# Ordering of the score matmuls against the mask-and-max reads in the attention phase, where two query blocks share a PSUM bank

A Trainium2 kernel in raw Bass, reviewed for correctness before it was run.

## The reference

~~~python
import numpy as np
import jax
import jax.numpy as jnp
def _softmax(x, axis=-1):
    return jax.nn.softmax(x, axis=axis)
def _gelu(x):
    return jax.nn.gelu(x, approximate=True)
def _silu(x):
    return jax.nn.silu(x)
def _sigmoid(x):
    return jax.nn.sigmoid(x)
def _layernorm(x, axis=-1, eps=1e-05):
    m = jnp.mean(x, axis=axis, keepdims=True)
    v = jnp.var(x, axis=axis, keepdims=True)
    return (x - m) / jnp.sqrt(v + eps)
def _scatter_add(tgt, idx, src, axis=0):
    return tgt.at[idx].add(src)
def _segment_sum(src, seg, n):
    return jax.ops.segment_sum(src, seg, n)
kernel_name = 'mk_seq_postln_d1_jaxref_r8_41ce86'
def setup_inputs(seed: int=0):
    np.random.seed(seed)
    _w = jnp.asarray
    def _L0_attn_setup():
        import jax, jax.numpy as jnp
        import numpy as np
        HEADS = 16
        DIM_HEAD = 64
        B, T, C = (4, 256, 128)
        def apply_rope(x):
            d = x.shape[-1]
            seq_len = x.shape[1]
            inv_freq = 1.0 / 10000.0 ** (jnp.arange(0, d, 2, dtype=jnp.float32) / d)
            pos = jnp.arange(seq_len, dtype=jnp.float32)
            ang = pos[:, None] * inv_freq[None, :]
            sin = jnp.sin(ang)[None]
            cos = jnp.cos(ang)[None]
            x1, x2 = (x[..., 0::2], x[..., 1::2])
            rot = jnp.stack([x1 * cos - x2 * sin, x1 * sin + x2 * cos], axis=-1)
            return rot.reshape(x.shape)
        key = jax.random.key(seed)
        ks = jax.random.split(key, 6)
        inner = HEADS * DIM_HEAD
        w = 0.02
        return {'x': jax.random.normal(ks[0], (B, T, C), dtype=jnp.float32), 'Wq': jax.random.normal(ks[1], (C, inner), dtype=jnp.float32) * w, 'Wk': jax.random.normal(ks[2], (C, inner), dtype=jnp.float32) * w, 'Wv': jax.random.normal(ks[3], (C, inner), dtype=jnp.float32) * w, 'Wo': jax.random.normal(ks[4], (inner, C), dtype=jnp.float32) * w, 'bo': jnp.zeros((C,), dtype=jnp.float32)}
    _L0_attn_in = _L0_attn_setup()
    def _L0_ffn_setup():
        import jax, jax.numpy as jnp
        import numpy as np
        B, S, H, E, K, I = (4, 256, 128, 8, 2, 512)
        GATE_EPS = 1e-06
        LN_EPS = 1e-05
        key = jax.random.key(seed)
        k0, k1, k2, k3 = jax.random.split(key, 4)
        x = jax.random.normal(k0, (B, S, H), jnp.float32)
        gate_w = jax.random.normal(k1, (E, H), jnp.float32) * np.float32(np.sqrt(2.0 / (H + E)))
        expert_bias = jnp.zeros((E,), jnp.float32)
        w_up = jax.random.normal(k2, (E, I, H), jnp.float32) * np.float32(np.sqrt(2.0 / (H + I)))
        w_down = jax.random.normal(k3, (E, H, I), jnp.float32) * np.float32(np.sqrt(2.0 / (H + I)))
        return {'x': x, 'gate_w': gate_w, 'expert_bias': expert_bias, 'w_up': w_up, 'w_down': w_down}
    _L0_ffn_in = _L0_ffn_setup()
    _d = {'L0_attn_x': _L0_attn_in['x'], 'L0_attn_Wq': _L0_attn_in['Wq'], 'L0_attn_Wk': _L0_attn_in['Wk'], 'L0_attn_Wv': _L0_attn_in['Wv'], 'L0_attn_Wo': _L0_attn_in['Wo'], 'L0_attn_bo': _L0_attn_in['bo'], 'L0_ffn_gate_w': _L0_ffn_in['gate_w'], 'L0_ffn_expert_bias': _L0_ffn_in['expert_bias'], 'L0_ffn_w_up': _L0_ffn_in['w_up'], 'L0_ffn_w_down': _L0_ffn_in['w_down']}
    _x0 = _d['L0_attn_x']
    _d['L0_attn_x'] = jax.random.normal(jax.random.fold_in(jax.random.key(seed), 1), (8, 512, 128), dtype=_x0.dtype)
    del _x0
    return _d
def reference(L0_attn_x, L0_attn_Wq, L0_attn_Wk, L0_attn_Wv, L0_attn_Wo, L0_attn_bo, L0_ffn_gate_w, L0_ffn_expert_bias, L0_ffn_w_up, L0_ffn_w_down):
    def _L0_attn_ref(x, Wq, Wk, Wv, Wo, bo):
        import jax, jax.numpy as jnp
        import numpy as np
        HEADS = 16
        DIM_HEAD = 64
        B, T, C = (4, 256, 128)
        def apply_rope(x):
            d = x.shape[-1]
            seq_len = x.shape[1]
            inv_freq = 1.0 / 10000.0 ** (jnp.arange(0, d, 2, dtype=jnp.float32) / d)
            pos = jnp.arange(seq_len, dtype=jnp.float32)
            ang = pos[:, None] * inv_freq[None, :]
            sin = jnp.sin(ang)[None]
            cos = jnp.cos(ang)[None]
            x1, x2 = (x[..., 0::2], x[..., 1::2])
            rot = jnp.stack([x1 * cos - x2 * sin, x1 * sin + x2 * cos], axis=-1)
            return rot.reshape(x.shape)
        b, t, c = x.shape
        h, d = (HEADS, DIM_HEAD)
        scale = d ** (-0.5)
        def split_heads(z):
            return z.reshape(b, t, h, d).transpose(0, 2, 1, 3).reshape(b * h, t, d)
        q = split_heads(x @ Wq)
        k = split_heads(x @ Wk)
        v = split_heads(x @ Wv)
        q = apply_rope(q)
        k = apply_rope(k)
        sim = jnp.einsum('bid,bjd->bij', q, k) * scale
        causal = jnp.tril(jnp.ones((t, t), dtype=bool))
        sim = jnp.where(causal[None], sim, -jnp.inf)
        attn = jax.nn.softmax(sim, axis=-1)
        out = jnp.einsum('bij,bjd->bid', attn, v)
        out = out.reshape(b, h, t, d).transpose(0, 2, 1, 3).reshape(b, t, h * d)
        return out @ Wo + bo
    def _L0_ffn_ref(x, gate_w, expert_bias, w_up, w_down):
        import jax, jax.numpy as jnp
        import numpy as np
        B, S, H, E, K, I = (4, 256, 128, 8, 2, 512)
        GATE_EPS = 1e-06
        LN_EPS = 1e-05
        logits = jnp.einsum('bsh,eh->bse', x, gate_w) + expert_bias
        weights = jax.nn.softmax(logits, axis=-1)
        top_w, top_i = jax.lax.top_k(weights, K)
        top_w = top_w / (jnp.sum(top_w, axis=-1, keepdims=True) + GATE_EPS)
        sparse_w = jnp.sum(jax.nn.one_hot(top_i, E, dtype=weights.dtype) * top_w[..., None], axis=-2)
        out = jnp.zeros_like(x)
        for e in range(E):
            h = jax.nn.gelu(jnp.einsum('bsh,ih->bsi', x, w_up[e]), approximate=False)
            y = jnp.einsum('bsi,hi->bsh', h, w_down[e])
            out = out + sparse_w[..., e:e + 1] * y
        mu = jnp.mean(out, axis=-1, keepdims=True)
        var = jnp.mean(jnp.square(out - mu), axis=-1, keepdims=True)
        out = (out - mu) * jax.lax.rsqrt(var + LN_EPS)
        return out + x
    x = L0_attn_x
    x = _layernorm(x + _L0_attn_ref(x, L0_attn_Wq, L0_attn_Wk, L0_attn_Wv, L0_attn_Wo, L0_attn_bo), axis=-1)
    x = _layernorm(x + _L0_ffn_ref(x, L0_ffn_gate_w, L0_ffn_expert_bias, L0_ffn_w_up, L0_ffn_w_down), axis=-1)
    return x
_drawn_inputs = setup_inputs
def setup_inputs(seed=0):
    import zlib
    import numpy as np
    out = dict(_drawn_inputs(seed))
    spreads = {'L0_attn_bo': (0.0, 0.1), 'L0_ffn_expert_bias': (0.0, 0.1)}
    factors = {'L0_attn_Wq': 8.0, 'L0_attn_Wk': 8.0}
    for name, (base, spread) in spreads.items():
        noise = np.random.default_rng([zlib.crc32(name.encode()), seed]).standard_normal(out[name].shape)
        drawn = base * np.exp(spread * noise) if base else spread * noise
        out[name] = jnp.asarray(drawn.astype(out[name].dtype))
    for name, factor in factors.items():
        out[name] = (out[name] * factor).astype(out[name].dtype)
    return out
~~~

## The kernel before

This version failed with a data race:

~~~text
PsumBankConflict: PSUM bank conflict (core 0): DVE READ(SB2) and the earlier PE WRITE(SB2) both use PSUM bank 2, partitions 0-31, and nothing orders them: the earlier instruction is PE instruction #17 and engine DVE is only synchronized with PE instructions through #15. Two engines may not access one 2048-byte PSUM bank within the same 32-partition quadrant at the same time, reads included and whether or not their bytes overlap (here partitions 0-127 on PE and 0-127 on DVE): the bank is one single-ported RAM per partition and the hardware does not arbitrate. On trn2 the NEFF runs to completion and NRT reports TRAINIUM_NC_ERROR_TYPE_PSUM_COLLISION (NRT_EXEC_COMPLETED_WITH_ERR, code 1004), a colliding read can return corrupted data and a colliding Activation or DVE write is mostly dropped; measured for every pairing of a PE write, an Activation read or write and a DVE read or write in one block, clean across quadrants and across banks. Order the two with a semaphore wait, or put them on different banks. (neuron-cc's scheduler fences such pairs, in a pass concourse does not run; Tile serializes the accesses to each PSUM bank.)
Prior Instruction I-1973 :  PE Matmult out=[dt.float32@SB2_set+384:[[512, 128], [1, 128]]] in=[dt.float32@kT0_set:[[512, 64], [1, 128]], dt.float32@qT0_set:[[512, 64], [1, 128]]] start_tensor_calc=True stop_tensor_calc=True tile_size=(64, 128) tile_position=(0, 0)  update:S[scored]++1
[cut]
~~~

Parts that the change does not touch are left out, as marked.

~~~python
import concourse.bass as bass
from concourse import mybir
from contextlib import ExitStack
F32 = mybir.dt.float32
F32R = mybir.dt.float32r
ALU = mybir.AluOpType
ACT = mybir.ActivationFunctionType
AX = mybir.AxisListType
P = 128
B, T, C = 8, 512, 128
D = 64
HEADS = 16
PAIRS = HEADS // 2
E, I = 8, 512
QB = T // P
NT = B * QB
IB = I // P
UNITS = B * PAIRS
BLK = 2 * QB
ORDER = [(0, 3), (1, 3), (0, 2), (1, 2), (0, 0), (1, 0), (0, 1), (1, 1)]
GROUPS = [[3], [2, 0], [1]]
FIRST_OF = [0, 2, 6]
DONE_BY = [2, 6, 8]
ROOT_AT = (1, 7)
VS = 4
K = 2
TILES = (B * T * K + E * (P - 1)) // P + 1
TILES += -TILES % 4
REGION = B * T + P
SPARE = E * REGION
Y0 = TILES * P
ROW = C + 2
XT = 4
LN_EPS = 1e-5
VAR, X1, LOGITS_READ, SHIFTED, CHOSEN, RANKS_READ, SLOTS, ROUTE = 3, 5, 6, 8, 23, 26, 34, 34
POOL_SET = 13
MAGIC = 1.5 * 2.0 ** 23
I32 = mybir.dt.int32
GATE_EPS = 1e-6
NEG = -3.0e38
HUGE = 3.0e38
def build_block(nc, xT_h, x_h, wqk_h, wv_h, wo_h, bo_h, cos_h, sin_h, gate_h, ebias_h, wup_h, wdown_h, xrows, yrows, out_h):
    ctx = ExitStack()
    with ctx:
        def sb(name, shape, dtype=F32):
            return ctx.enter_context(nc.sbuf_tensor(name, shape, dtype))
        def ps(name, shape=(P, 512)):
            return ctx.enter_context(nc.psum_tensor(name, list(shape), F32))
        def sem(name):
            return ctx.enter_context(nc.semaphore(name))
# ... lines 51 to 76 left out
        V = [sb(f"V{i}", [P, QB, P]) for i in range(VS)]
        PT = [sb(f"PT{i}", [P, 2, QB, T]) for i in range(2)]
        OT = [sb(f"OT{i}", [P, T]) for i in range(2)]
        Sm_of = {3: sb("Sm3", [P, 2, T]), 2: sb("Sm2", [P, 2, 3 * P]), 0: sb("Sm0", [P, 2, P]), 1: sb("Sm1", [P, 2, 2 * P])}
        Sm = [Sm_of[qb][:, h, :] for h, qb in ORDER]
        Pr_all = sb("Pr_all", [P, BLK, T])
        Pr = [Pr_all[:, i, :] for i in range(BLK)]
        q_cos, q_rot, k_cos, k_rot = (sb(n, [P, T]) for n in ("q_cos", "q_rot", "k_cos", "k_rot"))
        nmax = sb("nmax", [P, BLK])
        rsum = [sb(f"rsum{i}", [P, BLK]) for i in range(2)]
        rinv = sb("rinv", [P, BLK])
        y_half = [sb(f"y_half{i}", [P, QB, C]) for i in range(2)]
        st = sb("st", [P, QB, 6])
# ... lines 90 to 126 left out
        SB = [ps(f"SB{i}") for i in range(4)]
        TB = ps("TB", (P, 2, 512))
        AB = ps("AB")
        OB = ps("OB")
        XB, HB, FB = [AB, SB[3]], SB[0:2], [OB, SB[2]]
# ... lines 132 to 142 left out
        q_ready, k_ready, v_ready = sem("q_ready"), sem("k_ready"), sem("v_ready")
        scored = sem("scored")
        maxed = sem("maxed")
        exped = sem("exped")
# ... lines 147 to 211 left out
        def norm_order(delay):
            pairs = [((0, k), (1, k - 1)) if delay == 1 else ((1, k - 2), (0, k)) for k in range(B + 2)]
            return [(n, b) for pair in pairs for n, b in pair if 0 <= b < B]
        def gathered(n, b):
# ... lines 216 to 269 left out
        def _(pool):
# ... lines 271 to 291 left out
            def rotate_q(u, p):
                pool.wait_ge(q_read, u + 1)
                nc.gpsimd.tensor_tensor(q_rot[:, :], q_rot[:, :], sin_t[:, :], ALU.mult).then_inc(q_mul, 1)
                wait(pool, scored, BLK * (u - 1))
                pool.wait_ge(q_mul, u + 1)
                nc.gpsimd.tensor_tensor(qT[p][:, :], q_cos[:, :], q_rot[:, :], ALU.add).then_inc(q_ready, 1)
            def rotate_k(u, p):
                pool.wait_ge(k_read, u + 1)
                nc.gpsimd.tensor_tensor(k_rot[:, :], k_rot[:, :], sin_t[:, :], ALU.mult).then_inc(k_mul, 1)
                wait(pool, scored, BLK * (u - 1))
                pool.wait_ge(k_mul, u + 1)
                nc.gpsimd.tensor_tensor(kT[p][:, :], k_cos[:, :], k_rot[:, :], ALU.add).then_inc(k_ready, 1)
# ... lines 304 to 378 left out
        def _(pe):
# ... lines 380 to 387 left out
            def project_q(u, n, batch):
# ... lines 389 to 394 left out
                if isinstance(u, int) and u == 1:
                    pe.wait_ge(q_read, 1)
                else:
                    wait(pe, v_ready, u)
                project(AB, n, 0, batch).then_inc(q_proj, 1)
# ... lines 400 to 403 left out
            def project_v(u, n, batch, bank=AB):
# ... lines 405 to 413 left out
                last.then_inc(v_proj, 1)
            def score(u, p, group):
                for i, qb in enumerate(GROUPS[group]):
                    at = 3 * P * i
                    for h in range(2):
                        half = slice(D * h, D * h + D)
                        nc.tensor.matmul(SB[2 * (group % 2) + h][:, at:at + (qb + 1) * P], qT[p][half, qb * P:qb * P + P],
                                         kT[p][half, 0:(qb + 1) * P], start=True, stop=True).then_inc(scored, 1)
            def transpose(u, p, group):
                pe.wait_ge(exped, BLK * u + DONE_BY[group])
                wait(pe, pt_ready, 3 * u + group)
                for i, qb in enumerate(GROUPS[group]):
                    for h in range(2):
                        j = ORDER.index((h, qb))
# ... lines 428 to 467 left out
            def attention(u, p, n, batch, first, last):
                route = n is not None and not (isinstance(batch, int) and batch == 0)
                if first:
# ... lines 471 to 474 left out
                    pe.wait_ge(pool_set, POOL_SET)
                following = ((n + 1) % PAIRS, batch + 1 if n == PAIRS - 1 else batch)
                second = ((n + 2) % PAIRS, batch + 1 if n >= PAIRS - 2 else batch)
                pe.wait_ge(q_ready, u + 1)
                pe.wait_ge(k_ready, u + 1)
                wait(pe, maxed, BLK * u)
                score(u, p, 0)
                if route and n == 3:
# ... lines 483 to 501 left out
                if first:
                    pe.wait_ge(k_read, 1)
                    pe.wait_ge(v_ready, 1)
                else:
                    wait(pe, y_read, 2 * (u - 1))
                score(u, p, 1)
                pe.wait_ge(maxed, BLK * u + DONE_BY[0])
                score(u, p, 2)
                if not (last_batch(batch) and n >= PAIRS - 2):
                    project_q(u + 2, *second)
                transpose(u, p, 0)
                if not first:
                    pe.wait_ge(maxed, BLK * u + DONE_BY[1])
                    project_out(u - 1, 1 - p)
            attention_units(attention)
            u = UNITS - 1
            for group in (1, 2):
                transpose(u, 1, group)
            attend(u, 1, PAIRS - 1)
            project_out(u, 1)
            transpose_x1(B - 1, UNITS)
            logits(B - 1)
            pe.wait_ge(routed, ROUTE * (B - 1) + LOGITS_READ)
            rank(B - 1, UNITS)
            def transpose_x(t, s):
                p = s % 2
                pe.wait_ge(xt_in[s], 16 * (t // XT + 1))
                nc.tensor.transpose(XB[p][:, 0:P], xt[s][:, 0:C], ident[:, :]).then_inc(x_tr, 1)
            def up(t, s):
                p = s % 2
                pe.wait_ge(w_ready, t + 1)
                pe.wait_ge(xT_ready, t + 1)
                for ib in range(IB):
                    last = nc.tensor.matmul(HB[p][:, ib * P:ib * P + P], w_tile[p][:, ib * P:ib * P + P], xT[p][:, :],
                                            start=True, stop=True)
                last.then_inc(up_done, 1)
            def down(t, s, e):
                p = s % 2
                pe.wait_ge(gelu_done, t + 1)
                wait(pe, y_ready, t - 1)
                for ib in range(IB):
                    last = nc.tensor.matmul(FB[p][:, 0:C], hT[p][:, ib * P:ib * P + P],
                                            wdown[:, bass.ds(e * IB + ib, 1), :].rearrange("p a c -> p (a c)"),
                                            start=(ib == 0), stop=(ib == IB - 1))
                last.then_inc(down_done, 1)
            def expert(t):
                return pe.value_load(tile_expert[0:1, bass.ds(t, 1)], min_val=0, max_val=E - 1)
            def ffn(t, s, first, last):
                if first:
                    pe.wait_ge(tables_ready, 1)
                    pe.wait_ge(w_in, 32)
                    pe.wait_ge(routed, ROUTE * B)
                    pe.wait_ge(y_added, UNITS)
                    pe.wait_ge(v_ready, UNITS)
                    transpose_x(0, 0)
                e = None if first else expert(t - 1)
                if not last:
                    transpose_x(t + 1, (s + 1) % XT)
                up(t, s)
                if not first:
                    down(t - 1, (s - 1) % XT, e)
            tiles(pe, ffn)
            down(TILES - 1, XT - 1, expert(TILES - 1))
        @block.scalar
        def _(act):
            def copy_v(u, n, bank=AB):
                act.wait_ge(v_proj, u + 1)
                wait(act, pv_done, u - VS + 1)
                nc.scalar.activation(V[n % VS][:, :, :], bank[:, :].rearrange("k (b f) -> k b f", b=QB), ACT.Copy).then_inc(v_ready, 1)
            def exp(u, p, j):
                g, (h, qb) = BLK * u + j, ORDER[j]
                group = [qb in members for members in GROUPS].index(True)
                act.wait_ge(maxed, g + 1)
                if j == FIRST_OF[group]:
                    wait(act, transposed, 3 * (u - 1) + group + 1)
                if j == 0:
                    wait(act, inverted, u - 1)
                n = (qb + 1) * P
                nc.scalar.activation(Pr[j][:, 0:n], Sm[j], ACT.Exp, bias=nmax[:, j:j + 1], scale=-1.0,
                                     accum_out=rsum[p][:, h * QB + qb:h * QB + qb + 1]).then_inc(exped, 1)
            def copy_pt(u, p, group):
                act.wait_ge(transposed, 3 * u + group + 1)
                if group == 0:
                    wait(act, pv_done, u - 1)
                for i, qb in enumerate(GROUPS[group]):
                    at = 3 * P * i
                    last = nc.scalar.activation(PT[p][:, :, 0:qb + 1, qb * P:qb * P + P],
                                                TB[:, :, at:at + (qb + 1) * P].rearrange("k h (b q) -> k h b q", q=P),
                                                ACT.Copy)
                last.then_inc(pt_ready, 1)
            def copy_o(u, p):
                act.wait_ge(pv_done, u + 1)
                wait(act, y_done, u - 1)
                nc.scalar.activation(OT[p][:, :], OB[:, :], ACT.Copy).then_inc(o_ready, 1)
            def root(b):
                act.wait_ge(eps_set, 1)
                act.wait_ge(routed, ROUTE * b + VAR)
                nc.scalar.activation(sd[:, :], mv[:, :, 1], ACT.Sqrt, bias=eps_t[:, 0:1]).then_inc(sd_ready, 1)
            def copy_x1T(b):
                act.wait_ge(x1_tr, b + 1)
                nc.scalar.activation(x1T[:, :], OB[:, :], ACT.Copy).then_inc(x1T_ready, 1)
            def copy_rows(b):
                act.wait_ge(routed, ROUTE * b + X1)
                nc.scalar.activation(pay[:, :, 1, 0:C], pay[:, :, 0, 0:C], ACT.Copy).then_inc(pay_ready, 1)
                nc.scalar.activation(x_acc[:, bass.ds(b * QB, QB), :], pay[:, :, 0, 0:C], ACT.Copy).then_inc(x1_kept, 1)
            def exp_logits(b):
                act.wait_ge(routed, ROUTE * b + SHIFTED)
                nc.scalar.activation(wt[:, :, :], lg[:, :, :], ACT.Exp).then_inc(gate_exp, 1)
            def attention(u, p, n, batch, first, last):
                route = n is not None and not (isinstance(batch, int) and batch == 0)
                if first:
                    copy_v(0, 0, SB[3])
                else:
                    copy_pt(u - 1, 1 - p, 1)
                exp(u, p, 0)
                if route and n == 3:
                    copy_x1T(batch - 1)
                if n == PAIRS - 2 and not last_batch(batch):
                    act.wait_ge(x_next_in, 16 * (batch + 1))
                    act.wait_ge(k_proj, u + 2)
                    nc.scalar.activation(x_hi[:, :], x_next[:, :], ACT.Copy).then_inc(x_high, 1)
                if not first:
                    copy_pt(u - 1, 1 - p, 2)
                exp(u, p, 1)
                if not last:
                    copy_v(u + 1, n + 1)
                if n == PAIRS - 2 and not last_batch(batch):
                    act.wait_ge(v_proj, u + 2)
                    nc.scalar.activation(x_cur[:, :], x_next[:, :], ACT.Copy).then_inc(x_moved, 1)
                if not first:
                    copy_o(u - 1, 1 - p)
                if route and n == 3:
                    copy_rows(batch - 1)
                for j in range(2, BLK):
                    exp(u, p, j)
                    if j == 3:
                        copy_pt(u, p, 0)
                    if route and (n, j) == ROOT_AT:
                        root(batch - 1)
                    if route and (n, j) == (3, 6):
                        exp_logits(batch - 1)
            attention_units(attention)
            u = UNITS - 1
            for group in (1, 2):
                copy_pt(u, 1, group)
            copy_o(u, 1)
            nc.scalar.activation(warm[:, :], eps_t[:, :], ACT.Sqrt)
            root(B - 1)
            copy_x1T(B - 1)
            exp_logits(B - 1)
            copy_rows(B - 1)
            nc.scalar.activation(warm[:, :], eps_t[:, :], ACT.Gelu)
            def copy_xT(t, s):
                act.wait_ge(x_tr, t + 1)
                nc.scalar.activation(xT[s % 2][:, :], XB[s % 2][:, 0:P], ACT.Copy).then_inc(xT_ready, 1)
            def ffn(t, s, first, last):
                if first:
                    copy_xT(0, 0)
                if not last:
                    copy_xT(t + 1, s + 1)
                act.wait_ge(up_done, t + 1)
                nc.scalar.activation(hT[s % 2][:, :], HB[s % 2][:, :], ACT.Gelu).then_inc(gelu_done, 1)
            tiles(act, ffn)
            def root2_of(n, b):
                of = slice(QB * b, QB * b + QB)
                act.wait_ge(var2, gathered(n, b))
                nc.scalar.activation(sd2[:, n, of], mv2[:, n, of, 1], ACT.Sqrt, bias=eps_t[:, 0:1]).then_inc(root2, 1)
            def norm2_of(n, b):
                act.wait_ge(factors_ready, scaled(n, b))
                for i in range(QB * b, QB * b + QB - n):
                    last = nc.scalar.activation(f_acc[:, i, :], f_acc[:, i, :], ACT.Identity,
                                                bias=shift2[:, n, i:i + 1], scale=rstd2[:, n, i:i + 1])
                last.then_inc(normed2, 1)
            for k in range(B + 2):
                if k < B:
                    root2_of(0, k)
                if k >= 2:
                    norm2_of(1, k - 2)
                if k < B:
                    norm2_of(0, k)
                if 1 <= k <= B:
                    root2_of(1, k - 1)
        @block.vector
        def _(dve):
            steps = [0]
            def done(ins):
                steps[0] += 1
                ins.then_inc(chain, 1)
                dve.wait_ge(chain, steps[0])
            swap = [i ^ 1 for i in range(32)]
            def rope_q(u):
                dve.wait_ge(q_proj, u + 1)
                wait(dve, q_ready, u)
                nc.vector.tensor_tensor(q_cos[:, :], AB[:, :], cos_t[:, :], ALU.mult)
                nc.vector.stream_shuffle(q_rot[:, :], AB[:, :], swap).then_inc(q_read, 1)
            def rope_k(u):
                dve.wait_ge(k_proj, u + 1)
                wait(dve, k_ready, u)
                nc.vector.tensor_tensor(k_cos[:, :], AB[:, :], cos_t[:, :], ALU.mult)
                nc.vector.stream_shuffle(k_rot[:, :], AB[:, :], swap).then_inc(k_read, 1)
            def first_k():
                dve.wait_ge(k_proj, 1)
                nc.vector.tensor_tensor(k_cos[:, :], SB[2][:, :], cos_t[:, :], ALU.mult)
                nc.vector.stream_shuffle(k_rot[:, :], SB[2][:, :], swap).then_inc(k_read, 1)
                dve.wait_ge(k_read, 1)
                nc.vector.tensor_tensor(k_rot[:, :], k_rot[:, :], sin_t[:, :], ALU.mult).then_inc(k_mul, 1)
                dve.wait_ge(k_mul, 1)
                nc.vector.tensor_tensor(kT[0][:, :], k_cos[:, :], k_rot[:, :], ALU.add).then_inc(k_ready, 1)
            def mask_max(u, j):
                h, qb = ORDER[j]
                group = [qb in members for members in GROUPS].index(True)
                n, at = (qb + 1) * P, 3 * P * GROUPS[group].index(qb)
                dve.wait_ge(scored, BLK * u + j + 1)
                wait(dve, exped, BLK * (u - 1) + j + 1)
                nc.vector.tensor_tensor_reduce(out=Sm[j], in0=SB[2 * (group % 2) + h][:, at:at + n], in1=causal[:, T - n:T],
                                               scale=-0.125, scalar=HUGE, op0=ALU.add, op1=ALU.min,
                                               accum_out=nmax[:, j:j + 1]).then_inc(maxed, 1)
            def scale_y(u, p):
                dve.wait_ge(exped, BLK * (u + 1))
                nc.vector.reciprocal(rinv[:, :], rsum[p][:, :]).then_inc(inverted, 1)
                dve.wait_ge(inverted, u + 1)
                dve.wait_ge(y_done, u + 1)
                wait(dve, y_added, u)
                for h in range(2):
                    rows = rinv[:, h * QB:h * QB + QB].unsqueeze(2).to_broadcast([P, QB, C])
                    nc.vector.tensor_tensor(y_half[h][:, :, :], SB[2 + h][:, :].rearrange("t (b c) -> t b c", b=QB), rows,
                                            ALU.mult).then_inc(y_read, 1)
            def over_e(t):
                return t[:, :].unsqueeze(2).to_broadcast([P, QB, E])
            def over_t(t):
                return t[:, :].unsqueeze(1).to_broadcast([P, QB, E])
            def stats(b, tiles_):
                for i in tiles_:
                    last = nc.vector.bn_stats(st[:, i, :], x_tile(b, i))
                return last
            def sum_stats(b):
                for i in range(QB):
                    last = nc.vector.bn_aggr(mv[:, i, :], st[:, i, :])
                return last
            def norm_x1(b):
                for i in range(QB):
                    last = nc.vector.tensor_scalar(pay[:, i, 0, 0:C], x_tile(b, i), mv[:, i, 0:1], rstd[:, i:i + 1],
                                                   ALU.subtract, ALU.mult)
                return last
            def pick(weights, best, chosen):
                return [
                    lambda b: nc.vector.tensor_reduce(best[:, :], weights[:, :, :], AX.X, ALU.max),
                    lambda b: nc.vector.tensor_tensor(chosen[:, :, :], weights[:, :, :], over_e(best), ALU.is_equal),
                    lambda b: nc.vector.tensor_tensor(chosen[:, :, :], chosen[:, :, :], over_t(order), ALU.mult),
                    lambda b: nc.vector.tensor_reduce(s1[:, :], chosen[:, :, :], AX.X, ALU.max),
                    lambda b: nc.vector.tensor_tensor(chosen[:, :, :], chosen[:, :, :], over_e(s1), ALU.is_equal),
                ]
            def choose(b):
                nc.vector.tensor_tensor(cc[:, :, :], c1[:, :, :], c2[:, :, :], ALU.add)
                return nc.vector.scalar_tensor_tensor(out=den[:, :], in0=m1[:, :], scalar=GATE_EPS, in1=m2[:, :],
                                                      op0=ALU.add, op1=ALU.add)
            def row_weights(b):
                nc.vector.tensor_tensor(pay[:, :, 0, C], m1[:, :], den[:, :], ALU.mult)
                return nc.vector.tensor_tensor(pay[:, :, 1, C], m2[:, :], den[:, :], ALU.mult)
            def ahead(i):
                return lambda b: nc.vector.tensor_tensor(before_n[:, i, :], before_n[:, i - 1, :], ranks[:, QB + i - 1, :], ALU.add)
            def place_rows(b):
                nc.vector.tensor_tensor(next_row[:, :], before_n[:, QB - 1, :], ranks[:, 2 * QB - 1, :], ALU.add)
                return nc.vector.tensor_tensor(slots_f[:, :, :], before_n[:, :, :], ranks[:, 0:QB, :], ALU.add)
            def mask_slots(b):
                nc.vector.tensor_tensor(c1[:, :, :], c1[:, :, :], slots_f[:, :, :], ALU.mult)
                return nc.vector.tensor_tensor(c2[:, :, :], c2[:, :, :], slots_f[:, :, :], ALU.mult)
            def sum_slots(b):
                nc.vector.tensor_reduce(slot_f[:, :, 0], c1[:, :, :], AX.X, ALU.add)
                return nc.vector.tensor_reduce(slot_f[:, :, 1], c2[:, :, :], AX.X, ALU.add)
            def write_slots(b):
                nc.vector.tensor_copy(pay[:, :, :, C + 1], row_id[:, bass.ds(b * QB, QB), :])
                return nc.vector.tensor_copy(slot[:, :, :], slot_f[:, :, :])
            route_steps = [
                ((1, 5, 0), lambda b: [(y_added, PAIRS * (b + 1))], lambda b: stats(b, (0, 1))),
                ((1, 6, 0), None, lambda b: stats(b, (2, 3))),
                ((1, 7, 0), None, sum_stats),
                ((2, 5, 0), lambda b: [(sd_ready, b + 1)], lambda b: nc.vector.reciprocal(rstd[:, :], sd[:, :])),
                ((2, 6, 1), lambda b: [(rows_sent, 16 * QB * K * b)], norm_x1),
                ((3, 2, 0), lambda b: [(logits_done, b + 1)], lambda b: nc.vector.tensor_tensor(
                    lg[:, :, :], OB[:, 0:QB * E].rearrange("p (n e) -> p n e", e=E), over_t(ebias_t), ALU.add)),
                ((3, 2, 1), None, lambda b: nc.vector.tensor_reduce(m1[:, :], lg[:, :, :], AX.X, ALU.max)),
                ((3, 3, 0), None, lambda b: nc.vector.tensor_tensor(lg[:, :, :], lg[:, :, :], over_e(m1), ALU.subtract)),
                ((3, 7, 1), lambda b: [(gate_exp, b + 1)],
                 lambda b: nc.vector.tensor_reduce(s1[:, :], wt[:, :, :], AX.X, ALU.add)),
                ((4, 0, 0), None, lambda b: nc.vector.reciprocal(s1[:, :], s1[:, :])),
                ((4, 0, 1), None, lambda b: nc.vector.tensor_tensor(wt[:, :, :], wt[:, :, :], over_e(s1), ALU.mult)),
            ] + [((4, 1 + i // 2, i % 2), None, step) for i, step in enumerate(pick(wt, m1, c1))] + [
                ((4, 3, 1), None, lambda b: nc.vector.scalar_tensor_tensor(
                    out=w2[:, :, :], in0=c1[:, :, :], scalar=-2.0, in1=wt[:, :, :], op0=ALU.mult, op1=ALU.add)),
            ] + [((4, 4 + i // 2, i % 2), None, step) for i, step in enumerate(pick(w2, m2, c2))] + [
                ((4, 6, 1), None, choose),
                ((4, 7, 0), None, lambda b: nc.vector.reciprocal(den[:, :], den[:, :])),
                ((4, 7, 1), None, row_weights),
                ((5, 2, 0), lambda b: [(ranked, b + 1)], lambda b: nc.vector.tensor_copy(
                    ranks[:, :, :], OB[:, 0:2 * QB * E].rearrange("p (n e) -> p n e", e=E))),
                ((5, 2, 1), None, lambda b: nc.vector.tensor_copy(before_n[:, 0, :], next_row[:, :])),
                ((5, 4, 0), None, ahead(1)),
                ((5, 4, 1), None, ahead(2)),
                ((5, 5, 0), None, ahead(3)),
                ((5, 5, 1), None, place_rows),
                ((5, 6, 0), None, mask_slots),
                ((5, 6, 1), None, sum_slots),
                ((5, 7, 0), None, write_slots),
            ]
            assert len(route_steps) == ROUTE
            def route_step(b, place):
                for i, (at, needs, step) in enumerate(route_steps):
                    if place is None or at == place:
                        wait(dve, routed, ROUTE * b + i)
                        for semaphore, count in needs(b) if needs else []:
                            wait(dve, semaphore, count)
                        if i < VAR:
                            dve.sem_inc(stats_turn, 1)
                        step(b).then_inc(routed, 1)
            def attention(u, p, n, batch, first, last):
                route = n is not None and not (isinstance(batch, int) and batch == 0)
                if first:
                    dve.wait_ge(consts_in, 16 * 5)
                    rope_q(0)
                    first_k()
                    rope_q(1)
                    nc.vector.memset(eps_t[:, :], LN_EPS).then_inc(eps_set, 1)
                    dve.wait_ge(pool_set, POOL_SET)
                for j in range(BLK):
                    if j == 2 and not last:
                        rope_k(u + 1)
                    if n == PAIRS - 2 and not last_batch(batch) and j == 2:
                        dve.wait_ge(x_high, batch + 1)
                        nc.vector.tensor_tensor(x_lo[:, :], x_next[:, :], x_hi[:, :], ALU.subtract).then_inc(x_split, 1)
                    if route:
                        route_step(batch - 1, (n, j, 0))
                    mask_max(u, j)
                    if isinstance(u, int) and u == 1 and 0 < j <= QB:
                        dve.wait_ge(x_in, 16)
                        part = x_acc[:, (j - 1) * NT // QB:j * NT // QB, :]
                        nc.vector.tensor_tensor(part, part, bo_t[:, :].unsqueeze(1).to_broadcast([P, NT // QB, C]),
                                                ALU.add).then_inc(x_set, 1)
                    if route:
                        route_step(batch - 1, (n, j, 1))
                if not (last_batch(batch) and n >= PAIRS - 2):
                    rope_q(u + 2)
                if not first:
                    scale_y(u - 1, 1 - p)
            attention_units(attention)
            scale_y(UNITS - 1, 1)
            dve.wait_ge(y_added, UNITS)
            route_step(B - 1, None)
            dve.wait_ge(routed, ROUTE * B)
            nc.vector.tensor_copy(pad_at[:, :], next_row[0:1, :]).then_inc(pads_ready, 1)
            done(nc.vector.tensor_tensor(count[:, :], next_row[:, :], region[:, :], ALU.subtract))
            done(nc.vector.tensor_scalar(tiles_of[:, :], count[:, :], 1.0 / P, (P / 2 - 0.5) / P, ALU.mult, ALU.add))
            done(nc.vector.tensor_scalar(tiles_of[:, :], tiles_of[:, :], MAGIC, None, ALU.add))
            done(nc.vector.tensor_scalar(tiles_of[:, :], tiles_of[:, :], -MAGIC, None, ALU.add))
            done(nc.vector.memset(start[:, :], 0.0))
            done(nc.vector.tensor_copy(sums[0][:, :], tiles_of[:, :]))
            for n, k in enumerate((1, 2, 4)):
                src, dst = sums[n % 2], (sums[1] if n % 2 == 0 else sums[0]) if k < 4 else start[:, 1:E + 1]
                nc.vector.tensor_copy(dst[:, 0:k], src[:, 0:k])
                done(nc.vector.tensor_tensor(dst[:, k:E], src[:, k:E], src[:, 0:E - k], ALU.add))
            def by_expert(t):
                return t[0:1, 0:E].unsqueeze(1).to_broadcast([1, TILES, E])
            def by_tile(t):
                return t[0:1, :].unsqueeze(2).to_broadcast([1, TILES, E])
            done(nc.vector.tensor_tensor(past[:, :, :], by_tile(tile_no), by_expert(start), ALU.is_ge))
            done(nc.vector.tensor_reduce(exp_f[:, :], past[:, :, :], AX.X, ALU.add))
            done(nc.vector.tensor_scalar(exp_f[:, :], exp_f[:, :], -1.0, None, ALU.add))
            nc.vector.tensor_copy(tile_expert[:, :], exp_f[:, :])
            done(nc.vector.tensor_tensor(past[:, :, :], past[:, :, :], by_expert(start), ALU.mult))
            done(nc.vector.tensor_reduce(row_f[:, :], past[:, :, :], AX.X, ALU.max))
            done(nc.vector.tensor_tensor(row_f[:, :], tile_no[:, :], row_f[:, :], ALU.subtract))
            done(nc.vector.tensor_scalar(row_f[:, :], row_f[:, :], float(P), float(-SPARE), ALU.mult, ALU.add))
            done(nc.vector.scalar_tensor_tensor(out=row_f[:, :], in0=exp_f[:, :], scalar=float(REGION), in1=row_f[:, :],
                                                op0=ALU.mult, op1=ALU.add))
            done(nc.vector.tensor_scalar(ok_f[:, :], tile_no[:, :], start[0:1, E:E + 1], None, ALU.is_lt))
            done(nc.vector.tensor_tensor(row_f[:, :], row_f[:, :], ok_f[:, :], ALU.mult))
            done(nc.vector.tensor_scalar(row_f[:, :], row_f[:, :], float(SPARE), None, ALU.add))
            nc.vector.tensor_copy(tile_row[:, :], row_f[:, :]).then_inc(tables_ready, 1)
            def take_meta(t, s):
                wait(dve, ys_sent[s], 16 * (t // XT))
                dve.wait_ge(xt_in[s], 16 * (t // XT + 1))
                nc.vector.tensor_tensor(y_row[s][:, :], xt[s][:, C + 1:C + 2], pad_id[:, bass.ds(t, 1)], ALU.max)
                nc.vector.tensor_copy(y_weight[s][:, :], xt[s][:, C:C + 1]).then_inc(meta_taken, 1)
            def take_expert(t, s):
                e = dve.value_load(tile_expert[0:1, bass.ds(t, 1)], min_val=0, max_val=E - 1)
                wait(dve, up_done, t - 1)
                nc.vector.tensor_copy(w_tile[s % 2][:, :], wup[:, bass.ds(e * I, I)]).then_inc(w_ready, 1)
            def ffn(t, s, first, last):
                if first:
                    dve.wait_ge(tables_ready, 1)
                    dve.wait_ge(w_in, 32)
                    take_expert(0, 0)
                if not last:
                    take_expert(t + 1, (s + 1) % XT)
                take_meta(t, s)
                if not first:
                    weight_y(t - 1, (s - 1) % XT)
            def weight_y(t, s):
                dve.wait_ge(meta_taken, t + 1)
                dve.wait_ge(down_done, t + 1)
                nc.vector.tensor_scalar(ys[s][:, :], FB[s % 2][:, 0:C], y_weight[s][:, :], None, ALU.mult).then_inc(y_ready, 1)
            tiles(dve, ffn)
            weight_y(TILES - 1, XT - 1)
            def gather_stats(n, b, tiles_=range(QB)):
                for i in tiles_:
                    last = nc.vector.bn_stats(st2[:, n, QB * b + i, :], f_acc[:, QB * b + i, :])
                if i == QB - 1:
                    last.then_inc(stats_in, 1)
            def sum_stats2(n, b):
                dve.wait_ge(stats_in, gathered(n, b))
                for i in range(QB * b, QB * b + QB):
                    last = nc.vector.bn_aggr(mv2[:, n, i, :], st2[:, n, i, :])
                last.then_inc(var2, 1)
# ... lines 915 to 952 left out
def rope_tables():
# ... lines 954 to 957 left out
    cos = np.tile(np.repeat(np.cos(ang), 2, axis=0), (2, 1))
    sin = np.tile((np.sin(ang)[:, None, :] * sign).reshape(D, T), (2, 1))
    return np.ascontiguousarray(cos, np.float32), np.ascontiguousarray(sin, np.float32)
def kernel(**inputs):
# ... lines 962 to 984 left out
    args = [nc.dram_tensor(k, v.shape, mybir.dt.from_np(v.dtype), kind="ExternalInput").ap() for k, v in arrays.items()]
    args.append(nc.dram_tensor("xrows", (SPARE + P, ROW), F32, kind="Internal").ap())
    args.append(nc.dram_tensor("yrows", (Y0 + B * T * K, C), F32, kind="Internal").ap())
    out = nc.dram_tensor("out_0", (B * T, C), F32, kind="ExternalOutput").ap()
# ... lines 989 to 992 left out
~~~

## The change

The score blocks of one head are packed so that query blocks 2 and 0 share one PSUM bank, 384 and 128 columns wide. The mask-and-max step on the Vector engine now waits until the tensor engine has finished every score matmul of such a shared group before it reads the first block. Groups with a single query block keep the finer per-block wait, so the first and last blocks of a unit can still start early.

~~~diff
--- before.py
+++ after.py
@@ -710,9 +710,9 @@
             def mask_max(u, j):
                 h, qb = ORDER[j]
                 group = [qb in members for members in GROUPS].index(True)
                 n, at = (qb + 1) * P, 3 * P * GROUPS[group].index(qb)
-                dve.wait_ge(scored, BLK * u + j + 1)
+                dve.wait_ge(scored, BLK * u + (DONE_BY[group] if len(GROUPS[group]) > 1 else j + 1))
                 wait(dve, exped, BLK * (u - 1) + j + 1)
                 nc.vector.tensor_tensor_reduce(out=Sm[j], in0=SB[2 * (group % 2) + h][:, at:at + n], in1=causal[:, T - n:T],
                                                scale=-0.125, scalar=HUGE, op0=ALU.add, op1=ALU.min,
                                                accum_out=nmax[:, j:j + 1]).then_inc(maxed, 1)
~~~

## The check

The check is the build for the chip, then a run in the instruction-level simulator with its race detector on. The run must end, and the outputs must be finite and agree with the reference within bounds. The ways it can end:

A. it passes
B. a data race: two accesses to the same memory (SBUF, PSUM or DRAM) that nothing orders, a PSUM bank conflict among them
C. a semaphore race: a wait that different increments can meet, or an increment or clear that is not ordered with a wait and can change what the wait sees
D. deadlock or hang: instructions wait on each other for ever, whether the build finds the cycle, the simulator stops, or the run times out
E. NaN or inf turns up in an output or on the way
F. wrong values: finite, but they differ from the reference by more than the check allows
G. a read of memory that was never written or still holds another tile's data, or an access out of bounds
H. the build refuses the kernel: no space, an operand or instruction that the hardware rules do not allow, or a check of the builder such as low-precision accumulation
I. the chip stops the program with an error

## The review, before the run

**Score banks, group 1 (the failing place).** `SB[2 * (group % 2) + h]` sends group 1 to SB2 and SB3. `score` issues j=2 to SB2 columns 0–383, j=3 to SB3, j=4 to SB2 columns 384–511, j=5 to SB3. The old wait for j=2 was `8u+3`, which let the Vector engine read SB2 while j=4 was being written. The Trainium skill's PSUM page makes any two engines on one bank and quadrant a collision, even on disjoint columns. The new wait is `BLK * u + DONE_BY[1]` = 8u+6, which is after j=5. It applies to j=2 through j=5, so all four reads follow all four writes.

**Groups 0 and 2.** Each has one query block, so each bank gets one matmul. j=0 and j=6 use SB0; j=1 and j=7 use SB1. The waits 8u+1, 8u+2, 8u+7 and 8u+8 each cover the only write to the bank that is read. The next matmul on the other bank does not collide.

**Write after read on the same banks.**
- `score(u, p, 2)` rewrites SB0 and SB1 after `pe.wait_ge(maxed, BLK * u + DONE_BY[0])` = 8u+2. Safe.
- `score(u+1, ·, 0)` follows `wait(pe, maxed, BLK * u)` for its own unit, so all eight reads of the previous unit are done. Safe.
- `project_out(u - 1, 1 - p)` writes the banks that `scale_y` reads, SB2 and SB3, after maxed 8u+6. Safe.
- `score(u, p, 1)` waits `y_read` 2(u-1), and `scale_y` adds two per unit, so units 0 to u-2 have been read. Safe.
- In the first unit, SB2 and SB3 hold k and v. The `k_read` 1 and `v_ready` 1 waits cover them.

**Deadlock from the longer wait.** No tensor engine wait stands between the four matmuls of `score(u, p, 1)`, so `scored` goes from 8u+2 to 8u+6 without help from the Vector engine. What precedes them needs `scale_y(u-2)`, which ends the previous Vector trip. `rope_k(u+1)` runs before `mask_max(u, 2)`, so a `k_read` dependency is met too. `score(u, p, 2)` needs only maxed 8u+2. No cycle.

**Semaphore counts.** Only the tensor engine raises `scored`, eight per unit in ORDER sequence. DONE_BY = [2, 6, 8] matches the group sizes 2, 4, 2. The threshold is still an integer added to `BLK * u`, the same form as before.

**Packed writes.** j=4 has `start=True` in the bank that holds j=2's result. That clears bits, not data, and neither block accumulates. `up` packs four such matmuls per bank too.

**Other reuse.**
- `Sm[j]` and `nmax[:, j]` are protected by `exped` 8(u-1)+j+1.
- `Pr[j]` is protected by `transposed` 3(u-1)+group+1 at j = 0, 2, 6.
- TB is written after `pt_ready` 3u+group and read after `transposed` 3u+group+1, whole groups each time, so it has no similar partial overlap.
- `rsum[p]` is protected by `inverted` u-1, and `PT[p]` by `pv_done` u-1.

**Shapes and numerics.** The `Sm_of` widths 512, 384, 128 and 256 equal (qb+1)·128 for their blocks. Columns 3·128·i plus the block width end at 512 at most. `causal[:, T - n:T]` keeps the triangle on the last block. No arithmetic changed.

**FFN banks.** The first trip waits on `y_added`, `v_ready` and `routed`. `down` waits `y_ready` t-1. The HB and XB reuses follow earlier `gelu_done` and `xT_ready` waits.

**Least trust.** The tail calls `project_out(u, 1)` for unit 63, which overwrites SB2 and SB3 after `scale_y(62)`. The visible tail waits on `exped` do not order that read, because `scale_y(62)` comes after the last `mask_max`. The body of `project_out` is left out and must carry a `y_read` wait or its equivalent. The earlier failure named an early tensor engine instruction, #17, so it is no evidence about this later code. The edit does not touch it.

Chances: A 83%, B 9%, C 1%, D 2%, E 0.5%, F 2.5%, G 0.5%, H 1%, I 0.5%.

Forecast: A.

## The result

The version failed with a data race.

~~~text
RaceCondition: Single-core race (core 0)
WRITE(rinv) without proper synchronization with prior op READ(rinv) which is DVE instruction #1818, but this WRITE is only synchronized with DVE instructions through #1817.
Prior Instruction I-13134 : DVE TensorTensor wait:S[y_added]>=62 out=[dt.float32@y_half0_set:[[512, 128], [1, 512]]] in=[dt.float32@SB2_set:[[512, 128], [1, 512]], dt.float32@rinv_set:[[8, 128], [1, 4], [0, 128]]] op=AluOpType.mult  update:S[y_read]++1
Current Instruction I-13137 : DVE Reciprocal wait:S[exped]>=512 out=[dt.float32@rinv_set:[[8, 128], [1, 8]]] in=[dt.float32@rsum1_set:[[8, 128], [1, 8]]]  update:S[inverted]++1
~~~

## The repair

A later version passed the same check. Against the failing version:

~~~diff
--- before.py
+++ after.py
@@ -512,18 +512,19 @@
                 transpose(u, p, 0)
                 if not first:
                     pe.wait_ge(maxed, BLK * u + DONE_BY[1])
                     project_out(u - 1, 1 - p)
             attention_units(attention)
             u = UNITS - 1
             for group in (1, 2):
                 transpose(u, 1, group)
             attend(u, 1, PAIRS - 1)
+            pe.wait_ge(y_read, 2 * u)
             project_out(u, 1)
             transpose_x1(B - 1, UNITS)
             logits(B - 1)
             pe.wait_ge(routed, ROUTE * (B - 1) + LOGITS_READ)
             rank(B - 1, UNITS)
             def transpose_x(t, s):
                 p = s % 2
                 pe.wait_ge(xt_in[s], 16 * (t // XT + 1))
                 nc.tensor.transpose(XB[p][:, 0:P], xt[s][:, 0:C], ident[:, :]).then_inc(x_tr, 1)
@@ -712,18 +713,19 @@
                 group = [qb in members for members in GROUPS].index(True)
                 n, at = (qb + 1) * P, 3 * P * GROUPS[group].index(qb)
                 dve.wait_ge(scored, BLK * u + (DONE_BY[group] if len(GROUPS[group]) > 1 else j + 1))
                 wait(dve, exped, BLK * (u - 1) + j + 1)
                 nc.vector.tensor_tensor_reduce(out=Sm[j], in0=SB[2 * (group % 2) + h][:, at:at + n], in1=causal[:, T - n:T],
                                                scale=-0.125, scalar=HUGE, op0=ALU.add, op1=ALU.min,
                                                accum_out=nmax[:, j:j + 1]).then_inc(maxed, 1)
             def scale_y(u, p):
                 dve.wait_ge(exped, BLK * (u + 1))
+                wait(dve, y_read, 2 * u)
                 nc.vector.reciprocal(rinv[:, :], rsum[p][:, :]).then_inc(inverted, 1)
                 dve.wait_ge(inverted, u + 1)
                 dve.wait_ge(y_done, u + 1)
                 wait(dve, y_added, u)
                 for h in range(2):
                     rows = rinv[:, h * QB:h * QB + QB].unsqueeze(2).to_broadcast([P, QB, C])
                     nc.vector.tensor_tensor(y_half[h][:, :, :], SB[2 + h][:, :].rearrange("t (b c) -> t b c", b=QB), rows,
                                             ALU.mult).then_inc(y_read, 1)
             def over_e(t):
~~~

## Which parts matter

Each of these was run through the same check:

- only the part of the repair at lines 521 to 521 (from `project_out(u, 1)`) of the failing version: failed with a data race, as before
- only the part of the repair at lines 721 to 721 (from `nc.vector.reciprocal(rinv[:, :], rsum[p][:, :]).then_inc(inverted, 1)`) of the failing version: failed with a data race ("PsumBankConflict: PSUM bank conflict (core 0): PE WRITE(SB2) and the earlier DVE READ(SB2) both use PSUM bank 2, partitions 0-31, and nothing orders them: the earlier instruction is DVE instruction #1818 and engine PE is only synchronized with DVE instructions through #1816. Two engines may not access one 2048-byte PSUM bank within the same 32-partition quadrant at the same time, reads included and whether or not their bytes overlap (here partitions 0-127 on DVE and 0-127 on PE): the bank is one single-ported RAM per partition and the hardware does not a")

## Why

**The fault.** `rinv` is a single buffer (`rinv = sb("rinv", [P, BLK])`), and `scale_y` both writes and reads it. Its reciprocal writes all eight columns; then two multiplies read four columns each and raise `y_read`. Inside `scale_y`, only `dve.wait_ge(exped, BLK * (u + 1))` stands before the reciprocal. That wait says the exponentials of unit u are finished. It says nothing directly about the multiplies of unit u-1.

**Why earlier units were ordered anyway.** Trip u+1 contains eight `mask_max` calls between `scale_y(u-1)` and `scale_y(u)`. In that trip the tensor engine runs `wait(pe, y_read, 2 * (u - 1))` before `score(u, p, 1)`, which for trip u+1 means `y_read` >= 2u. That covers both multiplies of unit u-1. The Vector engine then waits for those scores through `scored`. So it learns by way of the tensor engine that its own multiplies ended.

**Why the last one was not.** Trip 63 ends with `scale_y(62, 0)`. The tail then calls `scale_y(UNITS - 1, 1)`, with no score matmul or `mask_max` between. The message matches: the multiply waits `y_added` >= 62, which is `wait(dve, y_added, u)` at u = 62. The reciprocal waits `exped` >= 512, which is 8·64, so u = 63. The `exped` wait traces back to the `mask_max` calls of unit 63, all issued before `scale_y(62)`. What the Vector engine knows beyond them is `dve.wait_ge(inverted, u + 1)`, which covers unit 62's reciprocal but not the multiplies after it. The tool names the h = 0 multiply; the h = 1 multiply is in the same position.

**Relation to the change.** The edited `mask_max` wait did not cause this. It raises the threshold for j = 2 to 4 and leaves the others as they were, so it adds order and removes none. The earlier run stopped at the SB2 conflict early in the program, and the tail lines are the same in both versions. That the older version has the same fault is an inference; it was not run past its first error.

**The repair.** `wait(dve, y_read, 2 * u)` before the reciprocal asks for 126 at u = 63, which is two increments for each of units 0 to 62. Both multiplies of unit 62 are then complete. This is a real order on completion, so it cures the `rinv` race. For the other units the threshold is already implied.

`pe.wait_ge(y_read, 2 * u)` before the tail's `project_out(u, 1)` cures a second fault with the same origin. Inside the loop, the `y_read` wait before `score(u, p, 1)` also protects SB2 and SB3 against `project_out`. The tail has no such score. With only the `scale_y` wait, the run failed with a PSUM conflict between a PE write and a DVE read of SB2. Alone, the PE wait left a data race. That follows from the code: in `scale_y` the `y_done` wait stands after the reciprocal, so an order gained through the projection comes too late. Both parts are needed.

**Not settled.** The text of the run with only the PE wait is not printed beyond "as before". The PSUM message is cut before it names the writing instruction. That the writer is the tail's `project_out` rests on the place of the repair that removed it.

## On a chip

For the `rinv` race itself nothing shown proves harm: it is a write after a read on one in-order engine, and the Trainium skill's VectorE page measures stale data only for a read after a write. The SB2 conflict behind it could do harm if the two accesses overlap, since the skill's PSUM page reports wrong data on colliding reads and completion status 1004; whether they would overlap in this tail is not shown.

## The review in hindsight

The review found the right place and the right missing edge, then applied it to one resource only. It wrote that "The visible tail waits on `exped` do not order that read, because `scale_y(62)` comes after the last `mask_max`." That same sentence decides `rinv`, which those multiplies also read and which the next `scale_y` overwrites after nothing but an `exped` wait.

The slip is in "Other reuse": it lists "`rsum[p]` is protected by `inverted` u-1" and never lists `rinv`, the single buffer written by the reciprocal that reads `rsum[p]`. The hazard between two calls on the same engine was left unchecked. The code shows that same-engine order needs a wait here: `dve.wait_ge(inverted, u + 1)` separates a Vector write from a Vector read. Listing the readers of `rinv` and stepping from trip 63 into `scale_y(UNITS - 1, 1)` would have settled it.

Its doubt about `project_out(u, 1)` fits the second partial run, whose cut message does not name the writer; the body that could have answered it is left out. It gave B 9 percent and forecast A. Its verdict that the edited wait closes the original SB2 conflict and that the edit leaves the tail untouched was correct.

## What to carry to other kernels

When a buffer's reuse is ordered only through another engine's work in the next loop trip, check the code after the loop, where that trip no longer exists. Go through every resource the last calls share, single SBUF buffers as well as PSUM banks: here both needed their own wait. Include hazards between two instructions of the Vector engine, since the race detector asks for a wait or an explicit drain there too. When a change fixes an early failure, read everything behind the point where the run used to stop as unproven.
